# A change to a kernel

A Trainium2 kernel in raw Bass. Each change is traced through the code before it is run; then its result is given, and at the end why.

## The inputs

From the reference program:

~~~python
kernel_name = 'mk_adj_resnorm_d2_adj_r2_d476c8'
~~~

The reference program's inputs, by name, type and shape:

~~~text
x: float32 [64, 128, 384]
adj: bool [64, 128, 128]
L0_gnn_Wq: float32 [384, 384]
L0_gnn_bq: float32 [384]
L0_gnn_Wk: float32 [384, 384]
L0_gnn_bk: float32 [384]
L0_gnn_Wv: float32 [384, 384]
L0_gnn_bv: float32 [384]
L0_gnn_Wf: float32 [384, 384]
L0_gnn_bf: float32 [384]
L1_gnn_W: float32 [12, 384, 32]
L1_gnn_b: float32 [32]
L1_gnn_w_src: float32 [12, 32, 1]
L1_gnn_w_dst: float32 [12, 32, 1]
L1_gnn_H_w: float32 [384, 384]
L1_gnn_H_b: float32 [384]
~~~

## The kernel

This version passes the check below. Parts that the changes do not touch are left out, as marked.

~~~python
from contextlib import ExitStack
import concourse.bass as bass
from concourse import mybir
ALU = mybir.AluOpType
ACT = mybir.ActivationFunctionType
F32 = mybir.dt.float32
F32R = mybir.dt.float32r
BF16 = mybir.dt.bfloat16
AX_X = mybir.AxisListType.X
B, N, D = 64, 128, 384
P = 128
C = D // P
G = 4
NG = B // G
H0, D0 = 6, 64
H1, D1 = 12, 32
# ... lines 17 to 24 stand in the diff
        def psum(name, shape, dt=F32):
            return ctx.enter_context(nc.psum_tensor(name, shape, dt))
        def sem(name):
            return ctx.enter_context(nc.semaphore(name))
        ps_a = psum("ps_a", [P, 512])
        ps_b = psum("ps_b", [P, 512])
        ps_s = psum("ps_s", [P, 2, 512])
        ps_c = psum("ps_c", [P, 512])
        ps_d = psum("ps_d", [P, 3, 512])
        ident = sb("ident", [P, P])
# ... lines 35 to 41 stand in the diff
        w_parts = {n: [sb(f"{n}_hi", [P, C, D], F32R), sb(f"{n}_lo", [P, C, D], F32R)]
                   for n in ("wq", "wk", "wv", "wf", "w1", "hw")}
        bq_col = sb("bq_col", [P, C])
        bq8 = sb("bq8", [P, C])
        bk_col = sb("bk_col", [P, C])
# ... lines 47 to 60 stand in the diff
        kT = sb("kT", [P, 2, C, G * N])
        v = sb("v", [P, 2, G, D])
        p0 = sb("p0", [P, 2, C, N])
        p0T = sb("p0T", [P, 2, C, N])
        ctxT = [sb("ctxT_hi", [P, C, N], F32R), sb("ctxT_lo", [P, C, N], F32R)]
        r0 = sb("r0", [P, D])
        s0 = sb("s0", [P, 64])
        max0, neg0, sum0, inv0 = (s0[:, 8 * k:8 * k + H0] for k in range(4))
        st0, mv0, ve0, rs0, nm0 = s0[:, 32:38], s0[:, 40:42], s0[:, 44:45], s0[:, 46:47], s0[:, 48:49]
        x1 = sb("x1", [P, 2, G, D])
        x1T = [sb("x1T_hi", [P, C, N], F32R), sb("x1T_lo", [P, C, N], F32R)]
# ... lines 72 to 78 stand in the diff
        dT = sb("dT", [3 * H1, N], BF16)
        z = sb("z", [P, H1, N])
        s1 = sb("s1", [P, 64])
        dmax, zmax, m1, neg1 = (s1[:, 12 * k:12 * k + H1] for k in range(4))
        p1T = sb("p1T", [P, H1, N])
# ... lines 84 to 86 left out
        f = sb("f", [P, H1, D1])
        fe = sb("fe", [P, H1, D1])
        r1 = sb("r1", [P, D])
        y = sb("y", [P, 2, D])
        stage = [z[:, :, :].rearrange("p a n -> p (a n)")[:, 0:C * D].rearrange("p (c n) -> p c n", c=C),
# ... lines 92 to 103 stand in the diff
        S = {n: sem(n) for n in names.split()}
        def wait(eng, name, value):
            if not isinstance(value, int) or value > 0:
                eng.wait_ge(S[name], value)
        def wait_apart(eng, name, value):
            if not isinstance(value, int):
                value = eng.to_reg(value)
                eng.wait_ge(S["ident_in_ready"], 16)
            wait(eng, name, value)
        W_ORDER = ["wq", "wk", "wv", "wf", "w1", "hw"]
        DRAM_W = {"wq": Wq, "wk": Wk, "wv": Wv, "wf": Wf, "hw": HwT}
        x_dram = x.rearrange("(g b) n d -> g n b d", b=G)
# ... lines 116 to 125 left out
        def parts(n):
            return n < NG, 1 <= n <= NG, 2 <= n <= NG + 1
        def has_tail(n, j, lag=1):
            return 0 <= G * (n - 2) + j - lag < B
# ... lines 130 to 137 stand in the diff
                if name == "w1":
                    for c in range(C):
                        sp.dma_start(stage[n % 2][:, c, :].rearrange("p (a e) -> p a e", a=H1),
                                     W1[:, c * P:(c + 1) * P, :].rearrange("a p e -> p a e")
                                     ).then_inc(S[f"weight_in_{n % 2}"], 16)
                else:
# ... lines 144 to 233 stand in the diff
                if j == 0:
                    wait(pe, "q_ready", 3 * g)
                    wait(pe, "k_ready", 3 * g)
                m = mask[:, t, :].unsqueeze(1) if isinstance(t, int) else mask[:, bass.ds(t, 1), :]
# ... lines 238 to 240 left out
                for i in range(C):
                    for o in range(2):
                        q_, k_ = (w[D0 * o:D0 * (o + 1), par, i, j * N:(j + 1) * N] for w in (qT, kT))
                        last = pe.matmul(ps_s[:, o, i * N:(i + 1) * N], q_, k_, start=False, stop=(i == C - 1))
                last.then_inc(S["scores_ready"], 1)
            def turn_p0(t):
                wait(pe, "p0_ready", t + 1)
                for o in range(2):
                    for i in range(C):
                        last = pe.transpose(ps_s[:, o, i * N:(i + 1) * N], p0[:, o, i, :], ident[:])
                last.then_inc(S["p0_turned"], 1)
            def context(t, g, par, j, n):
                if j == 0:
                    wait(pe, "v_ready", G * g)
# ... lines 255 to 258 left out
                else:
                    wait(pe, "ctx_lo", t)
                wait(pe, "p0T_even", t + 1)
                wait(pe, "p0T_odd", t + 1)
                for o in range(2):
                    for i in range(C):
                        hd = 2 * i + o
                        last = pe.matmul(ps_a[D0 * o:D0 * (o + 1), i * N:(i + 1) * N],
                                         v[:, par, j, hd * D0:(hd + 1) * D0], p0T[:, o, i, :], start=True, stop=True)
                last.then_inc(S["ctx_made"], 1)
            def project_out(t, g, j, n):
# ... lines 270 to 273 left out
                else:
                    wait(pe, "r0_ready", t)
                wait(pe, "ctx_lo", t + 1)
                if n == 1 and j == 0:
                    wait(pe, "weight_lo", 4)
                split_product(ps_b[:, 0:D], lambda a, c: ctxT[a][:, c, :],
                              lambda b, c: w_parts["wf"][b][:, c, :]).then_inc(S["out_made"], 1)
            def turn_x1(t, par, j):
                wait(pe, "f0_ready", t - 1)
                wait(pe, "x1_ready", t + 1)
                for c in range(C):
                    last = pe.transpose(ps_c[:, c * P:(c + 1) * P], x1[:, par, j, c * P:(c + 1) * P], ident[:])
                last.then_inc(S["x1_turned"], 1)
            def project_h_gate(t, n, j):
                wait(pe, "x1_lo", t + 1)
                wait(pe, "z_ready", t)
                if n == 2 and j == 0:
                    wait(pe, "weight_lo", 6)
                    wait(pe, "hb_moved", 16)
                    wait(pe, "pick_ready", 1)
                split_product(ps_d[:, 1, 0:D], lambda a, c: x1T[a][:, c, :],
                              lambda b, c: w_parts["w1"][b][:, c, :]).then_inc(S["h_made"], 1)
                for c in range(C):
                    for a, b in HI_LO:
# ... lines 298 to 319 stand in the diff
                for q, reader in ((0, "p1T_0"), (1, "p1T_1"), (2, "p1T_2")):
                    wait(pe, reader, t)
                wait(pe, "h_ready", t + 1)
                wait(pe, "gate_ready", t + 1)
                wait(pe, "dT_ready", t + 1)
                m = mask[:, t, :].unsqueeze(1) if isinstance(t, int) else mask[:, bass.ds(t, 1), :]
                for q in range(3):
                    pe.matmul(ps_d[:, q, :].rearrange("p (a n) -> p a n", a=4), ident_100[:],
                              m.broadcast_to([P, 4, N]), start=True, stop=False)
                    for a in range(4 * q, 4 * q + 4):
                        last = pe.matmul(ps_d[:, q, (a % 4) * N:(a % 4 + 1) * N], pick_b[:, a, :], dT[:],
                                         start=False, stop=(a % 4 == 3))
                last.then_inc(S["logits_ready"], 1)
            def turn_p1(t, next_is_here):
                if next_is_here:
                    wait(pe, "h_ready", t + 2)
                    wait(pe, "gate_ready", t + 2)
                for q in range(3):
                    wait(pe, "exp1_ready", 3 * t + q + 1)
                    for a in range(4 * q, 4 * q + 4):
                        last = pe.transpose(ps_d[:, q, (a % 4) * N:(a % 4 + 1) * N], z[:, a, :], ident[:])
                    last.then_inc(S["p1_turned"], 1)
            def apply_p1(t, par2, next_is_here):
                if next_is_here:
                    wait(pe, "dT_ready", t + 2)
                for q in range(3):
                    wait(pe, f"p1T_{q}", t + 1)
                    for a in range(4 * q, 4 * q + 4):
# ... lines 348 to 382 stand in the diff
                        turn_dst(tl)
                    if att:
                        project_out(ta, g, j, n)
                    if gat:
                        logits(tl)
                    if tail:
                        apply_p1(tl - 1, (j + 1) % 2, gat)
# ... lines 390 to 406 stand in the diff
                    wait(act, "q_made", 3 * g + m + 1)
                    act.activation(qT[:, par, m, :], bank[:], ACT.Identity, bias=bq8[:, m:m + 1],
                                   scale=D0 ** -0.5).then_inc(S["q_ready"], 1)
                def evacuate_k(m, bank):
                    wait(act, "k_made", 3 * g + m + 1)
                    act.activation(kT[:, par, m, :], bank[:], ACT.Identity,
                                   bias=bk_col[:, m:m + 1]).then_inc(S["k_ready"], 1)
                def exp1(t, q):
                    if q == 0:
                        wait(act, "leaky_ready", t + 1)
                        wait(act, "neg1_ready", t + 1)
# ... lines 418 to 429 stand in the diff
                    if gat:
                        wait(act, "x1_turned", tl + 1)
                        act.activation(x1T[0][:], ps_c[:, 0:D].rearrange("p (c n) -> p c n", c=C),
                                       ACT.Copy).then_inc(S["x1_hi"], 1)
                    if att:
                        wait(act, "neg_ready", ta + 1)
                        wait(act, "p0_turned", ta)
                        for o in range(2):
                            for i in range(C):
                                k = C * o + i
                                last = act.activation(p0[:, o, i, :], ps_s[:, o, i * N:(i + 1) * N], ACT.Exp,
                                                      bias=neg0[:, k:k + 1], accum_out=sum0[:, k:k + 1])
                        last.then_inc(S["exp0_ready"], 1)
                    if qkv and j == 0:
                        evacuate_q(0, ps_a)
                    elif qkv and j == 1:
                        evacuate_q(2, ps_a)
                    elif qkv and j == 2:
                        evacuate_k(1, ps_a)
# ... lines 449 to 514 stand in the diff
                    wait(dve, name_hi, count)
                    dve.tensor_tensor(parts_[1][:, :, at], source[:, 0:D].rearrange("p (c n) -> p c n", c=C),
                                      parts_[0][:, :, at].bitcast(F32), ALU.subtract).then_inc(S[name_lo], 1)
# ... lines 518 to 526 stand in the diff
                    tail = has_tail(n, j)
                    if att:
                        wait(dve, "scores_ready", ta + 1)
                        dve.tensor_reduce(max0.rearrange("p (o i) -> p o i", o=2),
                                          ps_s[:, :, 0:C * N].rearrange("p o (i n) -> p o i n", i=C),
                                          AX_X, ALU.max).then_inc(S["att_small"], 1)
                        wait(dve, "att_small", ta + 1)
                        wait(dve, "exp0_ready", ta)
                        dve.tensor_scalar(neg0, max0, -1.0, None, ALU.mult).then_inc(S["neg_ready"], 1)
# ... lines 536 to 540 left out
                    if tail:
# ... lines 542 to 546 left out
                        dve.tensor_tensor(zmax, dmax, src_, ALU.add).then_inc(S["max1_small"], 1)
                        wait(dve, "max1_small", 2 * tt + 1)
                        dve.scalar_tensor_tensor(m1, zmax, 0.2, zmax, ALU.mult, ALU.max).then_inc(S["max1_small"], 1)
                        wait(dve, "max1_small", 2 * tt + 2)
                        wait(dve, "exp1_ready", 3 * tt)
                        dve.tensor_scalar(neg1, m1, -1.0, None, ALU.mult).then_inc(S["neg1_ready"], 1)
                    if att:
                        wait(dve, "exp0_ready", ta + 1)
                        wait(dve, "p0_ready", ta)
                        dve.reciprocal(inv0, sum0).then_inc(S["inv0_ready"], 1)
                    if has_tail(n, j, 2):
# ... lines 558 to 571 left out
                        dve.scalar_tensor_tensor(r1[:], r1[:], 0.25, x1_, ALU.mult, ALU.add).then_inc(S["r1_ready"], 1)
                        wait(dve, "r1_ready", t2 + 1)
                        dve.bn_stats(st1, r1[:]).then_inc(S["mv1_ready"], 1)
                        wait_apart(dve, "mv1_ready", 2 * t2 + 1)
                        dve.bn_aggr(mv1, st1).then_inc(S["mv1_ready"], 1)
                    if gat:
                        wait(dve, "th_ready", tl + 1)
                        wait(dve, "ph_made", tl - 1)
                        dve.tensor_copy(h[:, j % 2, :, 0:D1], ps_d[:, 1, 0:D].rearrange("p (a e) -> p a e", a=H1)
                                        ).then_inc(S["h_ready"], 1)
                    if att:
                        wait(dve, "p0_turned", ta + 1)
                        wait(dve, "ctx_made", ta)
                        dve.tensor_copy(p0T[:, 1, :, :], ps_s[:, 1, 0:C * N].rearrange("p (i n) -> p i n", i=C)
                                        ).then_inc(S["p0T_odd"], 1)
# ... lines 587 to 602 stand in the diff
                                            ps_d[:, q, :].rearrange("p (a n) -> p a n", a=4)
# ... lines 604 to 610 stand in the diff
                        dve.bn_stats(st0, r0[:]).then_inc(S["mv0_ready"], 1)
                        wait_apart(dve, "mv0_ready", 2 * ta + 1)
                        dve.bn_aggr(mv0, st0).then_inc(S["mv0_ready"], 1)
                    if gat:
                        src = sd[:, j % 2, 0, :]
# ... lines 616 to 618 left out
                        wait(dve, "p1_turned", 3 * tl)
                        dve.tensor_tensor(z[:], ps_d[:, :, :].rearrange("p q (a n) -> p (q a) n", a=4),
                                          src.unsqueeze(2).broadcast_to([P, H1, N]), ALU.add).then_inc(S["z_ready"], 1)
                    if tail:
                        ph = ps_c[:, 0:H1 * E1].rearrange("p (a e) -> p a e", a=H1)
                        wait(dve, "ph_made", tt + 1)
                        dve.reciprocal(inv1.unsqueeze(2), ph[:, :, D1:E1]).then_inc(S["inv1_ready"], 1)
                        wait(dve, "inv1_ready", tt + 1)
                        wait(dve, "tail_small", 3 * (tt - 1) + 1)
                        dve.tensor_tensor(f[:], ph[:, :, 0:D1], inv1.unsqueeze(2).broadcast_to([P, H1, D1]),
                                          ALU.mult).then_inc(S["f0_ready"], 1)
# ... lines 630 to 662 stand in the diff
                pool.tensor_tensor(rs, ve, minus_half[:], ALU.pow).then_inc(S[small], 1)
                wait_apart(pool, small, count + 2)
                pool.tensor_scalar(nm, mv[:, 0:1], -1.0, None, ALU.mult).then_inc(S[small], 1)
                wait_apart(pool, small, count + 3)
                pool.tensor_scalar(out_ap, r, nm, rs, ALU.add, ALU.mult).then_inc(S[ready], 1)
            def iteration(g, par, n):
                qkv, att, gat = parts(n)
                for j in range(G):
                    ta, tl = G * (g - 1) + j, G * (g - 2) + j
                    tt = tl - 1
                    tail = has_tail(n, j)
                    if att:
                        wait(pool, "inv0_ready", ta + 1)
                        pool.tensor_tensor(p0[:].rearrange("p o i n -> p (o i) n"),
# ... lines 677 to 709 stand in the diff
                        normalise(r0[:], mv0, ve0, rs0, nm0, EPS, x1[:, 1 - par, j, :], "ln0_small", 3 * ta, None,
                                  "x1_ready")
                    if tail:
                        wait(pool, "f0_ready", tt + 1)
                        pool.tensor_tensor(f[:], f[:], b1_all[:].unsqueeze(1).broadcast_to([P, H1, D1]), ALU.add
# ... lines 715 to 719 left out
def kernel(**inputs):
    import numpy as _np
    import concourse.bacc as _bacc
    from concourse import mybir as _mybir
    from concourse.bass_utils import run_bass_kernel_spmd as _run
# ... lines 725 to 737 stand in the diff
    for name, a in held.items():
        a = _np.ascontiguousarray(a)
        arrays[f"in_{name}_dram"] = a
        args.append(nc.dram_tensor(f"in_{name}_dram", a.shape, _mybir.dt.from_np(a.dtype), kind="ExternalInput").ap())
    out = nc.dram_tensor("out_0_dram", (B, N, D), F32, kind="ExternalOutput").ap()
# ... lines 743 to 745 left out
~~~

## The check

Each version is built for the chip and then run in the instruction-level simulator with its race detector on. The run must end, and the outputs must be finite and agree with the reference within bounds. A version can fail by a data race, a semaphore race, a deadlock, NaN or inf, wrong values, a read of memory that it has not written, or a refusal by the build. The simulator fills memory that was never written with NaN and refuses most reads of bytes that still belong to an earlier tile. The race detector takes semaphore waits and drains, with what follows from them, as order. Queue order serves between TensorE's matmuls and transposes, except in the row-tile case below; on another engine it does not order a compute instruction's write after an earlier compute instruction's read, whatever the distance. It also counts as data races, when nothing orders them, two engines on one PSUM bank and 32-partition quadrant, reads included; two matmuls from different row tiles of one tiling mode into one bank and quadrant; and two Pool instructions in which different Q7 cores both read or both write the same 16 partitions, the cores being counted from each operand's start partition. A wait on an engine's compute instruction covers its earlier compute instructions. Most reads of SBUF or PSUM bytes last written under another tensor's name are refused, padding included.

## Change 1, to the kernel above

~~~diff
--- before.py
+++ after.py
@@ -17,8 +17,8 @@
 E1 = D1 + 1
 EPS = 1e-5
 HI_LO = ((0, 0), (1, 0), (0, 1))
-def build_program(nc, x, adj, Wq, bq, Wk, bk, Wv, bv, Wf, bf, W1, b1, w_src, w_dst, HwT, Hb,
-                  ident_in, block_in, pick_in, out):
+def build_program(nc, xT_in, x, adj, Wq, bq, Wk, bk, Wv, bv, Wf, bf, W1, b1, w_src, w_dst, HwT, Hb,
+                  ident_in, pick_in, out):
     with ExitStack() as ctx:
         def sb(name, shape, dt=F32):
             return ctx.enter_context(nc.sbuf_tensor(name, shape, dt))
@@ -35,7 +35,6 @@
         ident_b = sb("ident_b", [P, P], BF16)
         ident_53 = sb("ident_53", [P, P], BF16)
         ident_100 = sb("ident_100", [P, P], BF16)
-        block = sb("block", [P, C, H1])
         pick_b = sb("pick_b", [3 * H1, H1, P], BF16)
         ones_b = sb("ones_b", [3, P], BF16)
         minus_half = sb("minus_half", [P, 1])
@@ -47,14 +46,10 @@
         bv_all = sb("bv_all", [P, D])
         bf_all = sb("bf_all", [P, D])
         b1_all = sb("b1_all", [P, D1])
-        w_cols = sb("w_cols", [P, 2, C])
-        w_sd = sb("w_sd", [P, C, 2, H1])
-        hb_row = sb("hb_row", [1, D])
-        hb_rest = sb("hb_rest", [1, 2, D])
-        hb_split = sb("hb_split", [1, 3, D], BF16)
+        w_sd = sb("w_sd", [P, 2, D])
         hb_rows = sb("hb_rows", [3, D], BF16)
         mask = sb("mask", [P, B, N], BF16)
-        x_in = sb("x_in", [P, G, D])
+        x_cols = sb("x_cols", [P, C, G * N])
         xT = [sb("xT_hi", [P, C, G * N], F32R), sb("xT_lo", [P, C, G * N], F32R)]
         xb = sb("xb", [P, 2, G, D])
         qT = sb("qT", [P, 2, C, G * N])
@@ -72,7 +67,7 @@
         h = sb("h", [P, 2, H1, E1])
         th = sb("th", [P, D])
         gate = sb("gate", [P, 2, D])
-        thT = sb("thT", [P, C, N])
+        thw = sb("thw", [P, 2, D])
         sd = sb("sd", [P, 2, 2, H1])
         dst_rest = sb("dst_rest", [P, 2, H1])
         dst3 = sb("dst3", [P, 3, H1], BF16)
@@ -92,12 +87,15 @@
                  p1T[:, :, :].rearrange("p a n -> p (a n)")[:, 0:C * D].rearrange("p (c n) -> p c n", c=C)]
         x1_flat = x1[:].rearrange("p a j d -> p (a j d)")
         pick = x1_flat[0:3 * H1, 0:H1 * P].rearrange("p (a n) -> p a n", a=H1)
+        hb_row = r1[0:1, :]
+        hb_rest = y[0:1, :, :]
+        hb_split = gate[0:1, :, :].rearrange("p a d -> p (a d)").bitcast(BF16)[:, 0:3 * D].rearrange("p (a d) -> p a d", a=3)
         adj_u8 = x1_flat[:, 1536:1536 + B * N // 16].bitcast(mybir.dt.uint8).rearrange("p (b n) -> p b n", n=N)
         names = """ident_in_ready const_in weight_in_0 weight_in_1 adj_in x_in_ready weight_hi weight_lo mask_ready consts_ready pick_ready hb_moved
-            bias_ready wsd_ready stage_free x_turned x_hi x_lo xb_ready q_made q_ready k_made k_ready v_made v_ready
+            bias_in bias_ready hb_small x_hi x_lo xb_in xb_ready q_made q_ready k_made k_ready v_made v_ready
             scores_ready att_small neg_ready exp0_ready inv0_ready p0_ready p0_turned p0T_even p0T_odd
             ctx_made ctx_hi ctx_lo out_made r0_ready mv0_ready ln0_small x1_ready
-            x1_turned x1_hi x1_lo h_made h_ready th_ready gate_made gate_ready th_turned thT_ready sd_made
+            x1_turned x1_hi x1_lo h_made h_ready th_ready gate_made gate_ready thw_ready
             sd_ready split_small dst3_ready d_turned dT_ready logits_ready dmax_ready z_ready max1_small neg1_ready
             leaky_ready exp1_ready p1_turned p1T_0 p1T_1 p1T_2 ph_made inv1_ready f0_ready f1_ready
             fm_ready fe_ready tail_small r1_ready mv1_ready ln1_small y_ready y_stored_0 y_stored_1"""
@@ -130,8 +128,7 @@
         block_ = ctx.enter_context(nc.Block())
         @block_.sync
         def _(sp):
-            sp.dma_start(x_in[:], x_dram[0]).then_inc(S["x_in_ready"], 16)
-            sp.dma_start(ident[:], ident_in).then_inc(S["ident_in_ready"], 16)
+            sp.dma_start(x_cols[:], xT_in[0]).then_inc(S["x_in_ready"], 16)
             for n, name in enumerate(W_ORDER):
                 wait(sp, "weight_hi", n - 1)
                 wait(sp, "weight_lo", n - 1)
@@ -144,90 +141,86 @@
                     for c in range(C):
                         sp.dma_start(stage[n % 2][:, c, :],
                                      DRAM_W[name][c * P:(c + 1) * P, :]).then_inc(S[f"weight_in_{n % 2}"], 16)
+                if n == 0:
+                    sp.dma_start(ident[:], ident_in).then_inc(S["ident_in_ready"], 16)
             def iteration(g, par, n):
                 qkv, att, gat = parts(n)
+                if qkv:
+                    wait(sp, "r0_ready", G * (g - 1))
+                    sp.dma_start(xb[:, par, :, :], x_dram[g] if isinstance(g, int)
+                                 else x_dram[bass.ds(g, 1)].rearrange("o n b d -> (o n) b d")
+                                 ).then_inc(S["xb_in"], 16)
+                if n + 1 < NG:
+                    wait(sp, "x_lo", 2 * (g + 1))
+                    sp.dma_start(x_cols[:], xT_in[g + 1] if isinstance(g, int)
+                                 else xT_in[bass.ds(g + 1, 1)].rearrange("o p c n -> (o p) c n")
+                                 ).then_inc(S["x_in_ready"], 16)
                 for j in range(G):
                     if has_tail(n, j, 2):
                         t = G * (g - 2) + j - 2
                         wait(sp, "y_ready", t + 1)
                         dst = out_dram[t] if isinstance(t, int) else out_dram[bass.ds(t, 1)].rearrange("o n d -> (o n) d")
                         sp.dma_start(dst, y[:, j % 2, :]).then_inc(S[f"y_stored_{j % 2}"], 16)
-                    if j == 2 and n + 1 < NG:
-                        wait(sp, "xb_ready", G * (g + 1))
-                        wait(sp, "x_lo", G * (g + 1))
-                        sp.dma_start(x_in[:], x_dram[g + 1] if isinstance(g, int)
-                                     else x_dram[bass.ds(g + 1, 1)].rearrange("o n b d -> (o n) b d")
-                                     ).then_inc(S["x_in_ready"], 16)
             pipeline(sp, iteration)
             for k in range(2):
                 sp.wait_ge(S[f"y_stored_{k}"], 16 * B // 2)
         @block_.tensor
         def _(pe):
-            def split_product(out_ap, lhs, rhs):
-                for c in range(C):
+            def split_product(out_ap, lhs, rhs, chunks=range(C)):
+                for c in chunks:
                     for k, (a, b) in enumerate(HI_LO):
                         last = pe.matmul(out_ap, lhs(a, c), rhs(b, c), start=(c == 0 and k == 0),
                                          stop=(c == C - 1 and k == 2))
                 return last
-            def turn_x(g):
-                wait(pe, "x_in_ready", 16 * (g + 1))
-                wait(pe, "v_ready", G * g)
-                wait(pe, "ctx_lo", G * (g - 1))
-                wait(pe, "r0_ready", G * (g - 1))
-                for j in range(G):
-                    if j >= 2:
-                        wait(pe, "x_lo", G * g + j - 1)
-                    bank = (ps_a, ps_b)[j % 2]
-                    for c in range(C):
-                        last = pe.transpose(bank[:, c * P:(c + 1) * P], x_in[:, j, c * P:(c + 1) * P], ident[:])
-                    last.then_inc(S["x_turned"], 1)
-            def project_qk(name, m, bank, made):
-                split_product(bank[:], lambda a, c: w_parts[name][a][:, c, m * P:(m + 1) * P],
-                              lambda b, c: xT[b][:, c, :]).then_inc(S[made], 1)
+            def project_qk(name, m, bank, chunks=range(C)):
+                last = split_product(bank[:], lambda a, c: w_parts[name][a][:, c, m * P:(m + 1) * P],
+                                     lambda b, c: xT[b][:, c, :], chunks)
+                if chunks[-1] == C - 1:
+                    last.then_inc(S["q_made" if name == "wq" else "k_made"], 1)
             def project_v(j, bank):
                 split_product(bank[:, 0:D], lambda a, c: xT[a][:, c, j * N:(j + 1) * N],
                               lambda b, c: w_parts["wv"][b][:, c, :]).then_inc(S["v_made"], 1)
-            def fill(g, n, j, bank):
-                att = parts(n)[1]
-                ta = G * (g - 1) + j
+            def fill_a(g, n, j):
                 if j == 0:
-                    wait(pe, "x_lo", G * (g + 1))
-                elif att and bank == "a":
-                    wait(pe, "ctx_lo", ta)
-                if j > 0 and att and (bank == "b" or j == 3):
-                    wait(pe, "r0_ready", ta)
-                if j == 0 and bank == "a":
+                    wait(pe, "x_lo", 2 * (g + 1))
+                    wait(pe, "v_ready", G * g)
+                if parts(n)[1]:
+                    wait(pe, "ctx_lo", G * (g - 1) + j)
+                if j == 0:
                     if n == 0:
                         wait(pe, "weight_lo", 1)
-                    project_qk("wq", 0, ps_a, "q_made")
-                elif j == 0:
-                    project_qk("wq", 1, ps_b, "q_made")
-                elif j == 1 and bank == "a":
+                    project_qk("wq", 0, ps_a)
+                elif j == 1:
                     wait(pe, "q_ready", 3 * g + 1)
-                    project_qk("wq", 2, ps_a, "q_made")
-                elif j == 1:
-                    wait(pe, "q_ready", 3 * g + 2)
-                    if n == 0:
-                        wait(pe, "weight_lo", 2)
-                    project_qk("wk", 0, ps_b, "k_made")
-                elif j == 2 and bank == "a":
+                    project_qk("wq", 2, ps_a)
+                elif j == 2:
                     wait(pe, "q_ready", 3 * g + 3)
-                    project_qk("wk", 1, ps_a, "k_made")
-                elif j == 2:
-                    wait(pe, "k_ready", 3 * g + 1)
-                    project_qk("wk", 2, ps_b, "k_made")
-                elif bank == "a":
+                    project_qk("wk", 1, ps_a)
+                else:
                     if n == 0:
                         wait(pe, "weight_lo", 3)
                     wait(pe, "k_ready", 3 * g + 2)
                     project_v(0, ps_a)
+                    if parts(n)[1]:
+                        wait(pe, "r0_ready", G * (g - 1) + j)
                     wait(pe, "k_ready", 3 * g + 3)
                     project_v(1, ps_b)
-                else:
-                    wait(pe, "v_ready", G * g + 1)
-                    project_v(2, ps_a)
-                    wait(pe, "v_ready", G * g + 2)
-                    project_v(3, ps_b)
+            def fill_b(g, n, j, half):
+                chunks = (0, 1) if half == 0 else (2,)
+                if j == 3:
+                    wait(pe, "v_ready", G * g + 1 + half)
+                    project_v(2 + half, (ps_a, ps_b)[half])
+                    return
+                if half == 0:
+                    if parts(n)[1]:
+                        wait(pe, "r0_ready", G * (g - 1) + j)
+                    if j == 1:
+                        wait(pe, "q_ready", 3 * g + 2)
+                        if n == 0:
+                            wait(pe, "weight_lo", 2)
+                    elif j == 2:
+                        wait(pe, "k_ready", 3 * g + 1)
+                project_qk(*(("wq", 1), ("wk", 0), ("wk", 2))[j], ps_b, chunks)
             def scores(t, g, par, j):
                 wait(pe, "p0T_even", t)
                 wait(pe, "p0T_odd", t)
@@ -298,22 +291,8 @@
                         pe.matmul(ps_d[:, 2, 0:D], x1T[a][:, c, :], w_parts["hw"][b][:, c, :],
                                   start=(c == 0 and (a, b) == HI_LO[0]), stop=False)
                 pe.matmul(ps_d[:, 2, 0:D], ones_b[:], hb_rows[:], start=False, stop=True).then_inc(S["gate_made"], 1)
-            def turn_th(t):
-                wait(pe, "th_ready", t + 1)
-                for c in range(C):
-                    last = pe.transpose(ps_c[:, c * P:(c + 1) * P], th[:, c * P:(c + 1) * P], ident[:])
-                last.then_inc(S["th_turned"], 1)
-            def src_dst(t, n, j):
-                wait(pe, "thT_ready", t + 1)
-                if n == 2 and j == 0:
-                    wait(pe, "wsd_ready", 2)
-                for c in range(C):
-                    last = pe.matmul(ps_c[:, 0:2 * H1], thT[:, c, :], w_sd[:, c, :, :].rearrange("p s a -> p (s a)"),
-                                     start=(c == 0), stop=(c == C - 1))
-                last.then_inc(S["sd_made"], 1)
             def turn_dst(t):
-                wait_apart(pe, "sd_ready", t + 1)
-                wait(pe, "dst3_ready", t + 1)
+                wait_apart(pe, "dst3_ready", t + 1)
                 pe.transpose(ps_c[0:3 * H1, 0:N // 2].bitcast(BF16), dst3[:, :, :].rearrange("p s a -> p (s a)"),
                              ident_b[:]).then_inc(S["d_turned"], 1)
             def logits(t):
@@ -348,35 +327,30 @@
                         last = pe.matmul(ps_c[:, a * E1:(a + 1) * E1], p1T[:, a, :], h[:, par2, a, :],
                                          start=True, stop=True)
                 last.then_inc(S["ph_made"], 1)
-            pe.wait_ge(S["ident_in_ready"], 16)
-            pe.wait_ge(S["consts_ready"], 3)
             def iteration(g, par, n):
                 qkv, att, gat = parts(n)
-                if qkv:
-                    turn_x(g)
                 for j in range(G):
                     ta, tl = G * (g - 1) + j, G * (g - 2) + j
                     tail = has_tail(n, j)
                     if att:
                         if n == 1 and j == 0:
+                            wait(pe, "consts_ready", 3)
                             wait(pe, "mask_ready", 4)
                         scores(ta, g, 1 - par, j)
                     if gat:
                         turn_x1(tl, par, j)
                     if qkv:
-                        fill(g, n, j, "a")
+                        fill_a(g, n, j)
                     if gat:
                         project_h_gate(tl, n, j)
+                    if qkv:
+                        fill_b(g, n, j, 0)
                     if att:
                         turn_p0(ta)
-                    if gat:
-                        turn_th(tl)
                     if qkv:
-                        fill(g, n, j, "b")
+                        fill_b(g, n, j, 1)
                     if att:
                         context(ta, g, 1 - par, j, n)
-                    if gat:
-                        src_dst(tl, n, j)
                     if tail:
                         turn_p1(tl - 1, gat)
                     if gat:
@@ -390,17 +364,27 @@
             pipeline(pe, iteration)
         @block_.scalar
         def _(act):
-            act.dma_start(block[:], block_in).then_inc(S["const_in"], 16)
+            act.dma_start(bq_col[:], bq).then_inc(S["bias_in"], 16)
+            act.dma_start(bk_col[:], bk).then_inc(S["bias_in"], 16)
             act.dma_start(pick, pick_in).then_inc(S["const_in"], 16)
             for s, w in enumerate((w_src, w_dst)):
-                act.dma_start(w_cols[:, s, :], w).then_inc(S["const_in"], 16)
-            act.dma_start(bq_col[:], bq).then_inc(S["const_in"], 16)
-            act.dma_start(bk_col[:], bk).then_inc(S["const_in"], 16)
+                act.dma_start(w_sd[:, s, :], w.partition_broadcast(P)).then_inc(S["const_in"], 16)
             act.dma_start(bv_all[:], bv.partition_broadcast(P)).then_inc(S["const_in"], 16)
             act.dma_start(bf_all[:], bf.partition_broadcast(P)).then_inc(S["const_in"], 16)
             act.dma_start(b1_all[:], b1.partition_broadcast(P)).then_inc(S["const_in"], 16)
-            act.dma_start(hb_row[:], Hb.rearrange("(o d) -> o d", o=1)).then_inc(S["const_in"], 16)
-            act.wait_ge(S["bias_ready"], 1)
+            act.dma_start(hb_row, Hb.rearrange("(o d) -> o d", o=1)).then_inc(S["const_in"], 16)
+            def x_hi(g, half):
+                at = slice(2 * half * N, 2 * (half + 1) * N)
+                wait(act, "x_in_ready", 16 * (g + 1))
+                wait(act, "v_made", G * (g - 1) + 2 * (half + 1))
+                act.activation(xT[0][:, :, at], x_cols[:, :, at], ACT.Copy).then_inc(S["x_hi"], 1)
+            x_hi(0, 0)
+            x_hi(0, 1)
+            for n, name in enumerate(W_ORDER):
+                act.wait_ge(S[f"weight_in_{n % 2}"], 16 * C * (n // 2 + 1))
+                act.activation(w_parts[name][0][:], stage[n % 2], ACT.Copy).then_inc(S["weight_hi"], 1)
+                if n == 1:
+                    act.wait_ge(S["bias_ready"], 1)
             def iteration(g, par, n):
                 qkv, att, gat = parts(n)
                 def evacuate_q(m, bank):
@@ -418,12 +402,11 @@
                     for a in range(4 * q, 4 * q + 4):
                         last = act.activation(z[:, a, :], z[:, a, :], ACT.Exp, bias=neg1[:, a:a + 1])
                     last.then_inc(S["exp1_ready"], 1)
-                if qkv:
-                    for j in range(G):
-                        wait(act, "x_turned", G * g + j + 1)
-                        act.activation(xT[0][:, :, j * N:(j + 1) * N],
-                                       (ps_a, ps_b)[j % 2][:, 0:D].rearrange("p (c n) -> p c n", c=C),
-                                       ACT.Copy).then_inc(S["x_hi"], 1)
+                def turned_p1(t, q):
+                    wait(act, "p1_turned", 3 * t + q + 1)
+                    wait(act, "ph_made", t)
+                    act.activation(p1T[:, 4 * q:4 * q + 4, :], ps_d[:, q, :].rearrange("p (a n) -> p a n", a=4),
+                                   ACT.Copy).then_inc(S[f"p1T_{q}"], 1)
                 for j in range(G):
                     ta, tl = G * (g - 1) + j, G * (g - 2) + j
                     tail = has_tail(n, j)
@@ -449,66 +432,64 @@
                     if has_tail(n, j, 2):
                         wait(act, "fm_ready", tl - 1)
                         act.activation(fe[:], fe[:], ACT.Exp).then_inc(S["fe_ready"], 1)
+                    if gat:
+                        wait(act, "h_made", tl + 1)
+                        wait(act, "thw_ready", tl)
+                        act.activation(th[:], ps_d[:, 1, 0:D], ACT.Tanh).then_inc(S["th_ready"], 1)
                     if tail:
                         exp1(tl - 1, 0)
                     if gat:
-                        wait(act, "h_made", tl + 1)
-                        wait(act, "th_turned", tl)
-                        act.activation(th[:], ps_d[:, 1, 0:D], ACT.Tanh).then_inc(S["th_ready"], 1)
                         wait(act, "gate_made", tl + 1)
                         wait(act, "r1_ready", tl - 1)
                         act.activation(gate[:, j % 2, :], ps_d[:, 2, 0:D], ACT.Tanh,
                                        scale=0.5).then_inc(S["gate_ready"], 1)
+                    if tail:
+                        exp1(tl - 1, 1)
+                    if qkv and n + 1 < NG and j == 3:
+                        x_hi(g + 1, 0)
                     if att:
                         wait(act, "p0_turned", ta + 1)
                         wait(act, "ctx_made", ta)
                         act.activation(p0T[:, 0, :, :], ps_s[:, 0, 0:C * N].rearrange("p (i n) -> p i n", i=C),
                                        ACT.Copy).then_inc(S["p0T_even"], 1)
-                    if gat:
-                        wait(act, "th_turned", tl + 1)
-                        wait(act, "sd_made", tl)
-                        act.activation(thT[:], ps_c[:, 0:D].rearrange("p (c n) -> p c n", c=C),
-                                       ACT.Copy).then_inc(S["thT_ready"], 1)
-                    if tail:
-                        exp1(tl - 1, 1)
+                    if tail:
+                        exp1(tl - 1, 2)
                     if qkv and j == 0:
                         evacuate_q(1, ps_b)
                     elif qkv and j == 1:
                         evacuate_k(0, ps_b)
                     elif qkv and j == 2:
                         evacuate_k(2, ps_b)
-                    if tail:
-                        exp1(tl - 1, 2)
                     if att:
                         wait(act, "ctx_made", ta + 1)
                         wait(act, "out_made", ta)
                         act.activation(ctxT[0][:], ps_a[:, 0:D].rearrange("p (c n) -> p c n", c=C),
                                        ACT.Copy).then_inc(S["ctx_hi"], 1)
                     if tail:
-                        wait(act, "p1_turned", 3 * (tl - 1) + 1)
-                        wait(act, "ph_made", tl - 1)
-                        act.activation(p1T[:, 0:4, :], ps_d[:, 0, :].rearrange("p (a n) -> p a n", a=4),
-                                       ACT.Copy).then_inc(S["p1T_0"], 1)
+                        turned_p1(tl - 1, 0)
                     if gat:
                         wait(act, "d_turned", tl + 1)
                         wait(act, "logits_ready", tl)
                         act.activation(dT[:], ps_c[0:3 * H1, 0:N // 2].bitcast(BF16), ACT.Copy).then_inc(S["dT_ready"], 1)
+                    if tail:
+                        turned_p1(tl - 1, 1)
+                    if qkv and n + 1 < NG and j == 3:
+                        x_hi(g + 1, 1)
             pipeline(act, iteration)
         @block_.vector
         def _(dve):
-            dve.wait_ge(S["ident_in_ready"], 16)
-            dve.wait_ge(S["const_in"], 16 * 10)
-            dve.tensor_copy(ident_b[:], ident[:]).then_inc(S["consts_ready"], 1)
-            dve.tensor_scalar(ident_53[:], ident[:], 2.0 ** 53, None, ALU.mult).then_inc(S["consts_ready"], 1)
-            dve.tensor_scalar(ident_100[:], ident[:], 2.0 ** 100, None, ALU.mult).then_inc(S["consts_ready"], 1)
+            dve.wait_ge(S["bias_in"], 32)
             dve.tensor_scalar(bq8[:], bq_col[:], D0 ** -0.5, None, ALU.mult).then_inc(S["bias_ready"], 1)
             for n, name in enumerate(W_ORDER):
                 hi, lo = w_parts[name]
-                dve.wait_ge(S[f"weight_in_{n % 2}"], 16 * C * (n // 2 + 1))
-                dve.tensor_copy(hi[:], stage[n % 2]).then_inc(S["weight_hi"], 1)
                 dve.wait_ge(S["weight_hi"], n + 1)
                 dve.tensor_tensor(lo[:], stage[n % 2], hi[:].bitcast(F32), ALU.subtract).then_inc(S["weight_lo"], 1)
-            dve.wait_ge(S["weight_lo"], len(W_ORDER))
+                if n == 2:
+                    dve.wait_ge(S["ident_in_ready"], 16)
+                    dve.tensor_copy(ident_b[:], ident[:]).then_inc(S["consts_ready"], 1)
+                    dve.tensor_scalar(ident_53[:], ident[:], 2.0 ** 53, None, ALU.mult).then_inc(S["consts_ready"], 1)
+                    dve.tensor_scalar(ident_100[:], ident[:], 2.0 ** 100, None, ALU.mult).then_inc(S["consts_ready"], 1)
+            dve.wait_ge(S["const_in"], 16 * 7)
             def iteration(g, par, n):
                 qkv, att, gat = parts(n)
                 def lo_part(parts_, source, at, name_hi, count, name_lo):
@@ -518,9 +499,6 @@
                 def evacuate_v(j, bank):
                     wait(dve, "v_made", G * g + j + 1)
                     dve.tensor_tensor(v[:, par, j, :], bank[:, 0:D], bv_all[:], ALU.add).then_inc(S["v_ready"], 1)
-                if qkv:
-                    for j in range(G):
-                        lo_part(xT, (ps_a, ps_b)[j % 2], slice(j * N, (j + 1) * N), "x_hi", G * g + j + 1, "x_lo")
                 for j in range(G):
                     ta, tl = G * (g - 1) + j, G * (g - 2) + j
                     tt = tl - 1
@@ -587,16 +565,28 @@
                     if qkv and j == 3:
                         for b in (2, 3):
                             evacuate_v(b, (ps_a, ps_b)[b % 2])
+                    if gat:
+                        wait(dve, "thw_ready", tl + 1)
+                        dve.tensor_reduce(sd[:, j % 2, :, :], thw[:].rearrange("p s (a e) -> p s a e", a=H1), AX_X,
+                                          ALU.add).then_inc(S["sd_ready"], 1)
+                        dst = sd[:, j % 2, 1, :]
+                        wait(dve, "sd_ready", tl + 1)
+                        wait(dve, "d_turned", tl)
+                        dve.tensor_copy(dst3[:, 0, :], dst).then_inc(S["split_small"], 1)
+                        wait(dve, "split_small", 4 * tl + 1)
+                        dve.tensor_tensor(dst_rest[:, 0, :], dst, dst3[:, 0, :], ALU.subtract).then_inc(S["split_small"], 1)
+                        wait(dve, "split_small", 4 * tl + 2)
+                        dve.tensor_copy(dst3[:, 1, :], dst_rest[:, 0, :]).then_inc(S["split_small"], 1)
+                        wait(dve, "split_small", 4 * tl + 3)
+                        dve.tensor_tensor(dst_rest[:, 1, :], dst_rest[:, 0, :], dst3[:, 1, :], ALU.subtract
+                                          ).then_inc(S["split_small"], 1)
+                        wait(dve, "split_small", 4 * tl + 4)
+                        dve.tensor_copy(dst3[:, 2, :], dst_rest[:, 1, :]).then_inc(S["dst3_ready"], 1)
                     if att:
                         wait(dve, "ctx_made", ta + 1)
                         lo_part(ctxT, ps_a, slice(0, N), "ctx_hi", ta + 1, "ctx_lo")
-                    if gat:
-                        wait(dve, "sd_made", tl + 1)
-                        wait(dve, "dst3_ready", tl - 1)
-                        dve.tensor_copy(sd[:, j % 2, :, :], ps_c[:, 0:2 * H1].rearrange("p (s a) -> p s a", s=2)
-                                        ).then_inc(S["sd_ready"], 1)
-                    if tail:
-                        for q in (1, 2):
+                    if tail:
+                        for q in (2,):
                             wait(dve, "p1_turned", 3 * tt + q + 1)
                             wait(dve, "ph_made", tt)
                             dve.tensor_copy(p1T[:, 4 * q:4 * q + 4, :],
@@ -604,7 +594,7 @@
                                             ).then_inc(S[f"p1T_{q}"], 1)
                     if att:
                         wait(dve, "out_made", ta + 1)
-                        wait(dve, "xb_ready", ta + 1)
+                        wait(dve, "xb_ready", 2 * (g - 1) + j // 2 + 1)
                         wait(dve, "x1_ready", ta)
                         dve.tensor_tensor(r0[:], ps_b[:, 0:D], xb[:, 1 - par, j, :], ALU.add).then_inc(S["r0_ready"], 1)
                         wait(dve, "r0_ready", ta + 1)
@@ -630,33 +620,37 @@
             pipeline(dve, iteration)
         @block_.gpsimd
         def _(pool):
+            def x_lo(g, half):
+                at = slice(2 * half * N, 2 * (half + 1) * N)
+                wait(pool, "x_hi", 2 * g + half + 1)
+                pool.tensor_tensor(xT[1][:, :, at], x_cols[:, :, at], xT[0][:, :, at].bitcast(F32), ALU.subtract
+                                   ).then_inc(S["x_lo"], 1)
             pool.memset(minus_half[:], -0.5)
             pool.memset(ones_b[:], 1.0)
             for k in range(2):
                 pool.memset(h[:, k, :, D1:E1], 1.0)
+            x_lo(0, 0)
+            x_lo(0, 1)
             for s in range(4):
                 wait(pool, "mask_ready", s)
                 pool.dma_start(adj_u8, adj_dram[s]).then_inc(S["adj_in"], 16)
                 pool.wait_ge(S["adj_in"], 16 * (s + 1))
                 pool.tensor_scalar(mask[:, 16 * s:16 * s + 16, :], adj_u8, 1.0, -1.0, ALU.mult, ALU.add
                                    ).then_inc(S["mask_ready"], 1)
-            pool.wait_ge(S["const_in"], 16 * 10)
+            pool.wait_ge(S["const_in"], 16 * 7)
             pool.tensor_copy(pick_b[:], pick).then_inc(S["pick_ready"], 1)
-            for s in range(2):
-                pool.tensor_tensor(w_sd[:, :, s, :], block[:], w_cols[:, s, :].unsqueeze(2).broadcast_to([P, C, H1]),
-                                   ALU.mult).then_inc(S["wsd_ready"], 1)
-            pool.tensor_copy(hb_split[:, 0, :], hb_row[:]).then_inc(S["split_small"], 1)
-            pool.wait_ge(S["split_small"], 1)
-            pool.tensor_tensor(hb_rest[:, 0, :], hb_row[:], hb_split[:, 0, :], ALU.subtract).then_inc(S["split_small"], 1)
-            pool.wait_ge(S["split_small"], 2)
-            pool.tensor_copy(hb_split[:, 1, :], hb_rest[:, 0, :]).then_inc(S["split_small"], 1)
-            pool.wait_ge(S["split_small"], 3)
+            pool.tensor_copy(hb_split[:, 0, :], hb_row).then_inc(S["hb_small"], 1)
+            pool.wait_ge(S["hb_small"], 1)
+            pool.tensor_tensor(hb_rest[:, 0, :], hb_row, hb_split[:, 0, :], ALU.subtract).then_inc(S["hb_small"], 1)
+            pool.wait_ge(S["hb_small"], 2)
+            pool.tensor_copy(hb_split[:, 1, :], hb_rest[:, 0, :]).then_inc(S["hb_small"], 1)
+            pool.wait_ge(S["hb_small"], 3)
             pool.tensor_tensor(hb_rest[:, 1, :], hb_rest[:, 0, :], hb_split[:, 1, :], ALU.subtract
-                               ).then_inc(S["split_small"], 1)
-            pool.wait_ge(S["split_small"], 4)
-            pool.tensor_copy(hb_split[:, 2, :], hb_rest[:, 1, :]).then_inc(S["split_small"], 1)
-            pool.wait_ge(S["split_small"], 5)
-            pool.dma_start(hb_rows[:], hb_split[:]).then_inc(S["hb_moved"], 16)
+                               ).then_inc(S["hb_small"], 1)
+            pool.wait_ge(S["hb_small"], 4)
+            pool.tensor_copy(hb_split[:, 2, :], hb_rest[:, 1, :]).then_inc(S["hb_small"], 1)
+            pool.wait_ge(S["hb_small"], 5)
+            pool.dma_start(hb_rows[:], hb_split).then_inc(S["hb_moved"], 16)
             def normalise(r, mv, ve, rs, nm, eps, out_ap, small, count, done, ready):
                 pool.tensor_scalar(ve, mv[:, 1:2], eps, None, ALU.add).then_inc(S[small], 1)
                 wait(pool, small, count + 1)
@@ -677,33 +671,27 @@
                                            p0[:].rearrange("p o i n -> p (o i) n"),
                                            inv0.unsqueeze(2).broadcast_to([P, H0, N]), ALU.mult
                                            ).then_inc(S["p0_ready"], 1)
-                    if qkv and j < 2:
-                        for b in (2 * j, 2 * j + 1):
-                            wait(pool, "x_in_ready", 16 * (g + 1))
-                            wait(pool, "r0_ready", G * (g - 2) + b + 1)
-                            pool.tensor_tensor(xb[:, par, b, :], x_in[:, b, :], bf_all[:], ALU.add
-                                               ).then_inc(S["xb_ready"], 1)
+                    if gat:
+                        wait(pool, "th_ready", tl + 1)
+                        wait(pool, "sd_ready", tl)
+                        pool.tensor_tensor(thw[:], th[:].unsqueeze(1).broadcast_to([P, 2, D]), w_sd[:], ALU.mult
+                                           ).then_inc(S["thw_ready"], 1)
+                    if qkv and n + 1 < NG and j == 3:
+                        x_lo(g + 1, 0)
+                    if qkv and j in (1, 2):
+                        at = slice(2 * j - 2, 2 * j)
+                        wait(pool, "xb_in", 16 * (g + 1))
+                        pool.tensor_tensor(xb[:, par, at, :], xb[:, par, at, :],
+                                           bf_all[:].unsqueeze(1).broadcast_to([P, 2, D]), ALU.add
+                                           ).then_inc(S["xb_ready"], 1)
                     if has_tail(n, j, 2):
                         t2 = tl - 2
                         wait_apart(pool, "mv1_ready", 2 * t2 + 2)
                         wait_apart(pool, f"y_stored_{j % 2}", 16 * (2 * (g - 2) + (j - 2) // 2))
                         normalise(r1[:], mv1, ve1, rs1, nm1, EPS / 4, y[:, j % 2, :], "ln1_small", 3 * t2, None,
                                   "y_ready")
-                    if gat:
-                        dst = sd[:, j % 2, 1, :]
-                        base = 5 + 4 * tl
-                        wait_apart(pool, "sd_ready", tl + 1)
-                        wait_apart(pool, "d_turned", tl)
-                        pool.tensor_copy(dst3[:, 0, :], dst).then_inc(S["split_small"], 1)
-                        wait(pool, "split_small", base + 1)
-                        pool.tensor_tensor(dst_rest[:, 0, :], dst, dst3[:, 0, :], ALU.subtract).then_inc(S["split_small"], 1)
-                        wait_apart(pool, "split_small", base + 2)
-                        pool.tensor_copy(dst3[:, 1, :], dst_rest[:, 0, :]).then_inc(S["split_small"], 1)
-                        wait(pool, "split_small", base + 3)
-                        pool.tensor_tensor(dst_rest[:, 1, :], dst_rest[:, 0, :], dst3[:, 1, :], ALU.subtract
-                                           ).then_inc(S["split_small"], 1)
-                        wait_apart(pool, "split_small", base + 4)
-                        pool.tensor_copy(dst3[:, 2, :], dst_rest[:, 1, :]).then_inc(S["dst3_ready"], 1)
+                    if qkv and n + 1 < NG and j == 3:
+                        x_lo(g + 1, 1)
                     if att:
                         wait_apart(pool, "mv0_ready", 2 * ta + 2)
                         wait_apart(pool, "r1_ready", ta - 7)
@@ -725,13 +713,15 @@
     nc = _bacc.Bacc("TRN2", target_bir_lowering=False, num_devices=1)
     names = ["x", "adj"] + ["L0_gnn_" + n for n in ("Wq", "bq", "Wk", "bk", "Wv", "bv", "Wf", "bf")] + [
         "L1_gnn_" + n for n in ("W", "b", "w_src", "w_dst", "H_w", "H_b")]
-    held = {n: _np.asarray(inputs[n]) for n in names}
+    x_ = _np.asarray(inputs["x"])
+    held = {"xT": x_.reshape(NG, G, N, C, P).transpose(0, 4, 3, 1, 2).reshape(NG, P, C, G * N)}
+    held.update({n: _np.asarray(inputs[n]) for n in names})
     held["L1_gnn_H_w"] = held["L1_gnn_H_w"].T
-    for n in ("L0_gnn_bq", "L0_gnn_bk", "L1_gnn_w_src", "L1_gnn_w_dst"):
+    for n in ("L1_gnn_w_src", "L1_gnn_w_dst"):
+        held[n] = held[n].reshape(D)
+    for n in ("L0_gnn_bq", "L0_gnn_bk"):
         held[n] = held[n].reshape(C, P).T
     held["ident"] = _np.eye(P, dtype=_np.float32)
-    feature = _np.arange(P)[:, None, None] + P * _np.arange(C)[None, :, None]
-    held["block"] = (feature // D1 == _np.arange(H1)[None, None, :]).astype(_np.float32)
     row = _np.arange(3 * H1)[:, None, None] % H1
     held["pick"] = _np.broadcast_to(row == _np.arange(H1)[None, :, None], (3 * H1, H1, P)).astype(_np.float32)
     arrays, args = {}, []
~~~

### Trace

1. The diff in order.
   - Signature and inputs: `xT_in` is new, `block_in` is gone.
   - Buffers: `block`, `w_cols`, `hb_*` and `thT` are gone. `w_sd` is [P,2,D], and `x_cols` and `thw` are new. `hb_row`, `hb_rest` and `hb_split` become views of `r1`, `y` and `gate`.
   - Semaphores: `bias_in`, `hb_small`, `xb_in` and `thw_ready` are new.
   - SP: x arrives already transposed in `x_cols`. `xb` gets its own DMA on `xb_in`.
   - PE: `turn_x`, `turn_th` and `src_dst` are gone. `fill` becomes `fill_a` and `fill_b`, with a ps_b group split into chunks (0,1) and (2).
   - ACT: `x_hi`, the weight hi parts and p1T q=1 arrive, and exp1 moves.
   - DVE: `sd` is reduced from `thw`, the dst split moves here, and only q=2 remains.
   - Pool: `x_lo`, `thw` and an in-place `xb` add.
   - Host: the xT layout, and w_src and w_dst flattened.

2. Arguments and layout. `held` starts with xT, then the names, ident and pick, which matches `xT_in, x, adj, ... ident_in, pick_in`. The transpose (0,4,3,1,2) of (NG,G,N,C,P) gives [NG,P,C,G,N], so column j*N+n of chunk c holds feature c*P+p. That is what `project_v` slices. Per partition the removed buffers (x_in 6144, hb 6912, thT 1536, others) exceed the added ones (x_cols 6144, thw 3072, w_sd 3072), so space shrinks.

3. Aliased hb buffers. `const_in` has pick 1, w_sd 2, biases 3 and hb 1, which is 7 and equals `16 * 7`. The `hb_split` view needs 1152 bf16 of the 1536 in `gate`. Does ACT's first `gate` write overtake the hb DMA? It waits `gate_made`, and `project_h_gate` waits `hb_moved` 16 first. `y` and `r1` are written only at t2=0, after `hb_small` 5 and long chains through `p0_ready`. Closed.

4. Weights. For n=2, SP waits `weight_hi` 1 and `weight_lo` 1 before refilling z. ACT had waited the full `16 * C` on `weight_in_0` before its first hi, so the two rounds on that semaphore are separated. The removed DVE wait on `weight_lo` 6 raises the question of z being overwritten under an earlier read. PE waits `weight_lo` 6 before `h_made`, ACT's `th_ready` follows it, and DVE waits `th_ready` before writing z. Closed.

5. x path. `x_hi(0,0)` has a negative `v_made` target, so that wait is skipped, and it waits `x_in_ready` 16. At g=0, j=3, `x_hi(1,0)` waits `v_made` 2 and `x_in_ready` 32. Those v products follow all q/k products on PE, so columns 0..255 of xT are free. `x_hi(1,1)` waits `v_made` 4. SP refills `x_cols` only after `x_lo` 2(g+1), and `x_lo` waits `x_hi`, which waits `x_in_ready`. So consecutive DMAs on `x_in_ready` are separated. At g=14 the targets are `v_made` 58 and 60; the last group skips the refill.

6. Split ps_b group. For j=0, chunks 0 and 1 start with c=0, `turn_p0` then writes only ps_s, and chunk 2 follows with start False. `fill_a` waited `v_ready` 4g, and `fill_b` waits `r0_ready` 4(g-1)+j, so old readers of ps_b are done. Only the last chunk increments `q_made` or `k_made`. Closed.

7. `thw` and `sd`. ACT's th waits `thw_ready` tl, Pool waits `th_ready` tl+1 and `sd_ready` tl, and DVE waits `thw_ready` tl+1. The reduce runs over 32 of [P,2,12,32] into [P,2,12]. `split_small` gains 4 per t, and the waits are 4tl+1 to 4tl+4. `dst3` is rewritten after `d_turned` tl. `turn_dst` overwrites ps_c after `x1_lo`, which follows both readers. Closed.

8. p1T q=1 on ACT. It waits `p1_turned` 3t+2 and reads ps_d bank 1, while PE writes bank 2 or DVE reads bank 2. `logits` waits `p1T_1`, so the next write of bank 1 comes later. Closed.

9. `xb`. The writer is SP:
   - `wait(sp, "r0_ready", G * (g - 1))`, then the DMA with `then_inc(S["xb_in"], 16)`.
   - Pool: `wait(pool, "xb_in", 16 * (g + 1))` at j=1 and j=2.

   Counts for a middle group, g=5: group 6's DMA waits `r0_ready` 20. The twentieth r0 needs `p0_ready` of ta=19, which Pool issues at j=3 of g=5, after its `xb_in` waits at j=1 and j=2. The wait for 96 is therefore passed before group 6 adds anything.

10. First trips of the same pair. At n=0, g=0 the target is -4, so there is no wait, and group 0's DMA is issued into parity 0. SP then waits `x_lo` 2. Both those increments come from Pool's prologue calls `x_lo(0, 0)` and `x_lo(0, 1)`, which stand before the main loop. `has_tail` is false throughout n=0. At n=1, g=1 the target is G*0 = 0, which holds no order even if it is emitted as a register wait. Group 1's DMA is issued at once into parity 1. The next blocking wait, `x_lo` 4, stands after it.

11. Does anything place Pool's `xb_in >= 16` at n=0 before group 1's increments? SP has waited only on `weight_*` and on `x_lo` 2, and Pool's part of that is prologue work before the j=1 wait. So nothing does. Does the SP queue order the two completions? The Trainium skill's DMA page says completion is not FIFO per issuing engine, and that two DMAs in flight on one semaphore can let a wait pass before the earlier one has landed. Engines finishing group 1 can fill the count of 16 while part of group 0's `xb` is missing. Both DMAs increment `xb_in` while Pool waits for 16, so different increments can meet that wait.

12. Data effect. The two DMAs write different parities, so they do not overlap. The exposed access is Pool's read of parity 0 under a wait that is not uniquely met. The Pool writes to `xb` at g=1 wait for 32, the sum of both, which is sound.

13. Remaining places. `xb_ready` target 2(g-1)+j//2+1 matches two increments per group. `bias_in` 32 covers both biases before bq8, and ACT waits `bias_ready` before any q evacuation. PE's ident use follows `consts_ready` 3. No cycle shows in the printed lines; some DVE and Pool lines are left out.

14. Weighing. The one fault found is `xb_in` shared by groups 0 and 1 with no order between Pool's wait for 16 and group 1's DMA. It lies in program order and does not depend on the schedule. A semaphore race is the expected first report, with a data race on `xb` as the lesser alternative.

Verdict before the run: it fails with a semaphore race (chance of passing: 10 in 100).

### Result

The version failed with a semaphore race.

~~~text
SemaphoreRace: Pool (I-7552) waits for semaphore $117 xb_in >= 16, which can be met by SP (I-80) (incremented it to 16) and also by SP (I-83) (incremented it to 32): on hardware the wait may pass after either.
~~~

## Trying a fix

Steps 10 and 11 already found this. Pool (I-7552) is the wait `xb_in` >= 16 for group 0. SP (I-80), raising the count to 16, is group 0's `xb` DMA, and SP (I-83), raising it to 32, is group 1's. SP needs order after both of Pool's waits for a group, which `xb_ready` at 2g supplies.

~~~diff
--- before.py
+++ after.py
@@ -148,4 +148,5 @@
                 if qkv:
                     wait(sp, "r0_ready", G * (g - 1))
+                    wait(sp, "xb_ready", 2 * g)
                     sp.dma_start(xb[:, par, :, :], x_dram[g] if isinstance(g, int)
                                  else x_dram[bass.ds(g, 1)].rearrange("o n b d -> (o n) b d")
~~~

Pool adds two to `xb_ready` per group, at j=1 and j=2, each after its `xb_in` wait. A count of 2g therefore puts group g's DMA behind both waits of group g-1; at g=0 nothing is waited for. No cycle follows: those Pool steps need only DMAs that SP issued in earlier iterations, and `x_cols` for group g was refilled one iteration before. The remaining risk is a hidden fault in left-out lines. Chance of passing: 82 in 100.

The patched version passed the check.

The passing run confirms that the `xb_in` race is gone and that the new wait deadlocks nothing; the patched version was not run on a chip. The patch cures the fault. It gives up the overlap of group 1's `xb` DMA with group 0's; from group 2 on, `r0_ready` already held that order. One `xb_in` semaphore per parity would be another remedy, not run. Order after both of Pool's waits is also more than the rule asks: a wait of SP itself for `xb_in` at `16 * g` would put group g's DMA after the increments that Pool counts (not run).

## Why change 1 failed

A wait must not be satisfiable by increments that nothing orders after it or after those it counts. The Trainium skill's DMA page gives the ground: DMAs in flight on one semaphore can fill each other's count. A chip could let Pool add into rows that have not landed (not run). Before the change, x came once per group on `x_in_ready`, and the next load waited `xb_ready` at `G * (g + 1)`, after Pool's waits.

The trace in hindsight. Steps 9 to 11 decided it. Step 1's `hb_*` is too wide, since the buffer `hb_rows` stays, but nothing rests on it. Step 9 shows why later groups are safe, step 10 isolates groups 0 and 1, and step 11 applies the shared-semaphore warning to them. The result settles the doubt of step 14 in favour of a semaphore race over a data race on `xb`. The body of `pipeline` is left out, so the order of groups rests on its usual reading, which the counts in the message support. The patched version's pass agrees with what steps 2 to 8 and 13 closed.

To carry over. When a load gets its own DMA and semaphore, check at the first two trips, where lagged wait targets are zero or negative, that the second load, if it raises the same semaphore and the consumer waits for the first alone, is issued only after the consumer's wait for the first is passed or after the first load's full count has arrived.
